# A change to a kernel

A Trainium2 kernel in raw Bass. Each change is traced through the code before it is run; then its result is given, and at the end why.

## The inputs

From the reference program:

~~~python
kernel_name = 'mk_early_fusion_d1_tok_img256_r4_c5a8d3'
~~~

The reference program's inputs, by name, type and shape:

~~~text
x: float32 [4, 64, 128, 64]
txt: float32 [4, 128, 64]
L0_tok_W: float32 [64, 1152]
L0_attn_W_in: float32 [128, 64]
L0_attn_conv_w: float32 [64, 1, 4]
L0_attn_conv_b: float32 [64]
L0_attn_W_bc: float32 [128, 64]
L0_attn_b_bc: float32 [128]
L0_attn_W_lam: float32 [64, 64]
L0_attn_b_lam: float32 [64]
L0_attn_A: float32 [64, 64]
L0_attn_W_out: float32 [64, 64]
L0_ffn_Wq_pk: float32 [64, 512]
L0_ffn_pk_keys: float32 [2, 64, 8, 32]
L0_ffn_Wq: float32 [64, 512]
L0_ffn_keys_table: float32 [32768, 64]
L0_ffn_values_table: float32 [32768, 64]
L0_ffn_Wo: float32 [512, 64]
~~~

## The kernel

This version passes the check below. Parts that the changes do not touch are left out, as marked.

~~~python
from contextlib import ExitStack
import numpy as np
import concourse.bass as bass
from concourse import mybir
F32 = mybir.dt.float32
U32 = mybir.dt.uint32
ALU = mybir.AluOpType
ACT = mybir.ActivationFunctionType
AX = mybir.AxisListType
P = 128
BATCH, CHANNELS, TIME, VARS = 4, 64, 128, 64
PATCH, STRIDE = 16, 8
PATCHES = TIME // STRIDE
FREQS = PATCH // 2 + 1
DIM = 64
TEXT = 128
TOKENS = VARS * PATCHES
LEN = TOKENS + TEXT
TILES = LEN // P
STATE = 64
TAPS = 4
PAIRS = STATE // 2
CHUNKS = 3
CH = LEN // CHUNKS
UNITS = CHUNKS * PAIRS
LAG = 4
HEADS = 8
KEYS = 64
TOP = 16
FOLDED = TOP // 2
KEYDIM = 32
ROW = 2 * DIM
LIMITS = [TOP // (a + 1) for a in range(TOP)]
PLACES = [sum(LIMITS[:a]) for a in range(TOP)]
CANDS = sum(LIMITS)
LOWEST = float(np.finfo(np.float32).min)
MASKED = -1e30
LN_EPS = 1e-5
DECAY_EPS = 1e-6
NORMS = [("in", 0), ("in", 1), ("out", 0), ("in", 2), ("out", 1), ("out", 2)]
PICKS = 4
CREDIT = 2
RANK_STEPS = 25
TICKS = ((5, 5, 4, 4), (5, 5, 4, 0), (4, 4, 4, 4), (4, 4, 4, 4), (0, 0, 0, 0),
         (0, 4, 4, 4), (4, 4, 4, 3), (3, 3, 3, 0), (0, 0, 0, 0))
FOLLOWING = {
# ... lines 47 to 54 left out
def attended(t, s):
    if s:
        return t, s - 1
    return (t - 1, HEADS // 2 - 1) if t else None
def stages(kind):
# ... lines 60 to 79 left out
    for t in range(TILES):
        for s in range(HEADS // 2):
# ... lines 82 to 88 left out
            for stage in FOLLOWING.get((t, s), ()):
                if ahead or stage[0] == "out" and stage[1]:
                    yield stage
        if ahead or t + 2 < TILES:
            yield "sim", t + 2, 0
    yield "step", TILES - 1, (HEADS // 2, range(0))
    yield "finish", TILES - 1, 0
    yield "close", TILES - 1, 0
def wide_steps(kind):
    out = ["weff", "wcomb"] if kind == "first" else []
    for name, a, s in stages(kind):
        if name == "tok":
            out += [("tok", a)]
        elif name == "front":
            out += [("in", a, ("mean", "var", "proj", "gates")[s])]
        elif name == "out" and s:
            out += [("out", a, ("mean", "var")[s - 1])]
        elif name == "sim":
            out += [("sim", a)]
        elif name == "step" and attended(a, s[0]):
            t, pair = attended(a, s[0])
            out += [(what, t, h) for h in (2 * pair, 2 * pair + 1) for what in ("score", "turned")]
    return out
def small_steps(kind, filled):
    out = []
    for name, a, s in stages(kind):
        if name == "query":
            out += [("q", a), ("res", a)]
        elif name == "out" and s == 0:
            out += [("out", a)]
        elif name == "step" and s[0] < HEADS // 2:
            s = s[0]
            out += [] if filled else [("kv", a, 2 * s), ("kv", a, 2 * s + 1)]
            out += [("keys", a, s)]
    return out
class Count:
    def __init__(self, sem, lists):
        self.sem = sem
        self.at = {kind: {key: i for i, key in enumerate(steps)} for kind, steps in lists.items()}
        self.first, self.turn = len(lists["first"]), len(lists["turn"])
    def before(self, kind, b, key):
        i = self.at[kind][key]
        return i if kind == "first" else b * self.turn + (self.first + i)
    def after(self, kind, b, key):
        i = self.at[kind][key] + 1 if key else 0
        return i if kind == "first" else b * self.turn + (self.first + i)
def program(nc, x, text, text_t, w_tok, dft, w_in, conv_w, conv_b, w_bc, b_bc, w_lam, b_lam, decay, w_out,
            w_qpk, keys, w_q, tables, w_o, ident_d, fold_d, causal_d, out):
    kinds = ("first", "turn", "last")
    with ExitStack() as ctx:
        def sb(name, shape, dt=F32):
            return ctx.enter_context(nc.sbuf_tensor(name, shape, dt))
        def ps(name, shape):
            return ctx.enter_context(nc.psum_tensor(name, shape, F32))
        def sem(name):
            return ctx.enter_context(nc.semaphore(name))
# ... lines 145 to 188 left out
        def ring(first, n):
            return [arena[:, (first + i) * CH:(first + i + 1) * CH] for i in range(n)]
# ... lines 191 to 193 left out
        sims = sb("sims", [P, 2 * HEADS, KEYS])
        top_v = sb("top_v", [P, 2 * HEADS, TOP])
        top_i = sb("top_i", [P, 2 * HEADS, TOP], U32)
        idx1 = sb("idx1", [P, HEADS, TOP])
        cand = sb("cand", [P, HEADS, CANDS])
        cand_i = sb("cand_i", [P, HEADS, CANDS])
        best = sb("best", [P, HEADS, TOP])
        best_at = sb("best_at", [P, HEADS, TOP], U32)
        hot = sb("hot", [P, 2, TOP, CANDS])
        row_f = sb("row_f", [P, HEADS, TOP])
        expo = sb("expo", [P, HEADS, TOP])
        zsum = sb("zsum", [P, HEADS])
        zinv = sb("zinv", [P, HEADS])
        row_i = sb("row_i", [P, 3, HEADS * TOP], U32)
        weight = sb("weight", [P, 3, HEADS, TOP])
        rows = sb("rows", [P, HEADS, TOP, ROW])
        vals = sb("vals", [P, TILES, HEADS, DIM])
        k_nat = sb("k_nat", [P, 2, DIM])
# ... lines 212 to 221 left out
        out_s = sb("out_s", [P, DIM])
        rows_flat = rows[:].rearrange("p h j r -> p (h j r)")
        w18 = rows_flat[0:2 * FREQS, 0:DIM * CHANNELS].rearrange("r (o c) -> r o c", o=DIM)
        wqpk_s = rows_flat[0:KEYDIM, 4096:5120].rearrange("d (g i) -> d g i", i=DIM)
# ... lines 226 to 235 left out
        wide_drained = Count(sem("wide_drained"), {k: wide_steps(k) for k in kinds})
        small_filled = Count(sem("small_filled"), {k: small_steps(k, True) for k in kinds})
        small_drained = Count(sem("small_drained"), {k: small_steps(k, False) for k in kinds})
        squared = sem("squared")
        log_ready = sem("log_ready")
        inv_ready = sem("inv_ready")
        newton = sem("newton")
        normed = sem("normed")
        convolved = sem("convolved")
        u_copied = sem("u_copied")
        sig_exp = sem("sig_exp")
        sig_step = sem("sig_step")
        lam_ready = sem("lam_ready")
        lam2_ready = sem("lam2_ready")
        z_log = sem("z_log")
        picked = sem("picked")
        z_ready = sem("z_ready")
        b_ready = sem("b_ready")
        c_ready = sem("c_ready")
        bu_ready = sem("bu_ready")
        scaled = sem("scaled")
        scanned = sem("scanned")
        carried = sem("carried")
        cy_ready = sem("cy_ready")
        y_summed = sem("y_summed")
        gated = sem("gated")
        h1_copied = sem("h1_copied")
        rank_step = sem("rank_step")
        shifted = sem("shifted")
        expo_ready = sem("expo_ready")
        row_i_ready = sem("row_i_ready")
        weight_ready = sem("weight_ready")
        gathered = [sem(f"gathered{h}") for h in range(HEADS)]
        weighted = sem("weighted")
        halved = sem("halved")
        rows_summed = [sem(f"rows_summed{h}") for h in range(HEADS)]
        max_ready = sem("max_ready")
        o_filled = sem("o_filled")
        o_inv = sem("o_inv")
        o_normed = sem("o_normed")
        o_turned = sem("o_turned")
        o_t_ready = sem("o_t_ready")
        fin_filled = sem("fin_filled")
        out_ready = sem("out_ready")
        stored = sem("stored")
        loads = [
            (ident[:], ident_d), (fold[:], fold_d), (causal[:], causal_d), (dft_s[:], dft),
            (w18, w_tok), (wqpk_s, w_qpk), (keys_s, keys),
            (win[:, 0, :], w_in[:, 0:DIM]), (win[:, 1, :], w_in[:, DIM:]), (win[:, 2, :], w_in[:, DIM:]),
            (cw[0:DIM, :], conv_w), (cw[DIM:P, :], conv_w), (cb[0:DIM, :], conv_b), (cb[DIM:P, :], conv_b),
            (wbc[:], w_bc), (bbc[:], b_bc), (wlam[:, 0, :], w_lam), (wlam[:, 1, :], w_lam),
            (blam[0:DIM, :], b_lam), (blam[DIM:P, :], b_lam), (wout, w_out), (raw_a, decay),
            (wq[:], w_q), (wo[:], w_o),
        ]
        def ring_free(eng, s, value):
            if not isinstance(value, int) or value > 0:
                eng.wait_ge(s, value)
        def plain(eng):
            eng.sem_inc(passed, 1)
        def norm_of(i, where, c):
            return len(NORMS) * i + NORMS.index((where, c))
        def cols_of(c):
            return slice(c * CH, (c + 1) * CH)
        def tick_batch(b, v):
            return (b, v) if v < UNITS + LAG else (b + 1, v - UNITS - LAG)
        block = ctx.enter_context(nc.Block())
        @block.sync
        def _(sync):
            for dst, src in loads:
                sync.dma_start(dst, src).then_inc(weights_in, 16)
            def load_half(kind, b, i, half):
# ... lines 307 to 317 left out
                else:
                    last = 64 - STRIDE
                    sync.dma_start(x2[CHANNELS:P, 0:last, :],
                                   x[i, :, lo + STRIDE:TIME, :]).then_inc(x_in[1], 16)
                    sync.dma_start(x2[CHANNELS:P, last:64, :],
                                   x[i, :, TIME - 1:TIME, :].broadcast_to([CHANNELS, STRIDE, VARS])
                                   ).then_inc(x_in[1], 16)
            def store(b, t):
                sync.wait_ge(out_ready, TILES * b + t + 1 + CREDIT)
                sync.dma_start(out[b, t * P:(t + 1) * P, :], out_s[:]).then_inc(stored, 16)
# ... lines 328 to 339 left out
        def _(pool):
# ... lines 341 to 345 left out
            def gather(b):
                for t in range(TILES):
                    g = TILES * b + t
                    pool.wait_ge(row_i_ready, g + 1)
                    for h in range(HEADS):
                        pool.wait_ge(rows_summed[h], g + CREDIT)
                        plain(pool)
                        for j in range(TOP):
                            at = h * TOP + j
                            nc.gpsimd.indirect_dma_start(
                                rows[:, h, j, :], None, tables,
                                bass.IndirectOffsetOnAxis(ap=row_i[:, t % 3, at:at + 1], axis=0),
                            ).then_inc(gathered[h], 16)
            with pool.Fori(0, BATCH - 1) as b:
                gather(b)
            gather(BATCH - 1)
        @block.scalar
        def _(act):
            nc.scalar.preload_act_table_set(EXP_AND_LN)
            act.wait_ge(weights_in, 16 * len(loads))
            act.wait_ge(wide_filled.sem, wide_filled.after("first", 0, "weff"))
            nc.scalar.copy(w_eff[:].rearrange("p k o -> p (k o)"), wide_flat[:, 0:512]).then_inc(wide_drained.sem, 1)
            act.wait_ge(wide_filled.sem, wide_filled.after("first", 0, "wcomb"))
            nc.scalar.copy(wcomb[:], wide_flat[0:DIM, 0:1024]).then_inc(wide_drained.sem, 1)
            act.wait_ge(set_up, 2)
            nc.scalar.activation(sp[1], sp[0], ACT.Exp).then_inc(spread, 1)
            act.wait_ge(set_up, SETUP_STEPS)
            def full(kind, b, key):
                act.wait_ge(wide_filled.sem, wide_filled.after(kind, b, key))
            def inverse_root(kind, b, i, where, c):
                n = norm_of(i, where, c)
                full(kind, b, (where, c, "var"))
                nc.scalar.activation(sq, wide[0:DIM, 0, 0:CH], ACT.Ln, bias=ln_eps[0:DIM, :]).then_inc(log_ready, 1)
                act.wait_ge(log_ready, n + 1)
                nc.scalar.activation(sq, sq, ACT.Exp, scale=-0.5).then_inc(inv_ready, 1)
            def tok(kind, b, i, half):
                full(kind, b, ("tok", half))
                if half == 0:
                    ring_free(act, h1_copied, CHUNKS * i)
                dst = h_t[:, 0:TOKENS].rearrange("o (v n) -> o n v", n=PATCHES)[:, 8 * half:8 * half + 8, :]
                src = wide[0:DIM, 0, :].rearrange("o (n v) -> o n v", v=VARS)
                nc.scalar.copy(dst, src).then_inc(wide_drained.sem, 1)
# ... lines 388 to 402 left out
            def tick(i, u):
                if u >= UNITS:
                    return
                c, p = divmod(u, PAIRS)
                done = UNITS * i + u
                s = sig[:, c * CH:(c + 1) * CH]
                if p == 0:
                    act.wait_ge(sig_step, 2 * (CHUNKS * i + c) + 2)
                ring_free(act, c_ready, done - PICKS + 1)
                nc.scalar.copy(pick[u % PICKS][:], fold[:, 2 * p:2 * p + 2].unsqueeze(2).broadcast_to([P, 2, DIM])
                               ).then_inc(picked, 1)
                ring_free(act, scanned, done - 2)
                nc.scalar.activation(lam_r[u % 3], s, ACT.Exp, scale=coef[:, p:p + 1]).then_inc(lam_ready, 1)
                ring_free(act, scaled, done - 1)
                nc.scalar.activation(z_r[u % 2], s, ACT.Exp, scale=coef2[:, p:p + 1]).then_inc(lam2_ready, 1)
                act.wait_ge(lam2_ready, done + 1)
                nc.scalar.activation(z_r[u % 2], z_r[u % 2], ACT.Ln, bias=one_eps[:], scale=-1.0
                                     ).then_inc(z_log, 1)
                act.wait_ge(z_log, done + 1)
                nc.scalar.activation(z_r[u % 2], z_r[u % 2], ACT.Exp, scale=0.5).then_inc(z_ready, 1)
            def out_of_scan(kind, b, i, c, part):
                if part == 2:
                    inverse_root(kind, b, i, "out", c)
                    act.wait_ge(normed, norm_of(i, "out", c) + 1)
                    nc.scalar.copy(h1_t[:, cols_of(c)], h_t[:, cols_of(c)]).then_inc(h1_copied, 1)
            def query(kind, b, t):
                act.wait_ge(small_filled.sem, small_filled.after(kind, b, ("q", t)))
                nc.scalar.mul(q_t[:].rearrange("p a t -> p (a t)"), small[:], DIM ** -0.5
                              ).then_inc(small_drained.sem, 1)
                act.wait_ge(small_filled.sem, small_filled.after(kind, b, ("res", t)))
                act.wait_ge(out_ready, TILES * b + t - 1 + CREDIT)
                nc.scalar.copy(res[:, t % 3, :], small[:, 0:DIM]).then_inc(small_drained.sem, 1)
            def sim(kind, b, t, g):
                full(kind, b, ("sim", t))
                ring_free(act, rank_step, RANK_STEPS * g)
                nc.scalar.copy(sims[:].rearrange("p g k -> p (g k)"), wide_flat[:, 0:1024]
                               ).then_inc(wide_drained.sem, 1)
            def exponentials(g):
                act.wait_ge(shifted, g + 1)
                ring_free(act, weight_ready, g)
                nc.scalar.activation(expo[:], best[:], ACT.Exp).then_inc(expo_ready, 1)
            def exponential_row(g, t, h):
                act.wait_ge(max_ready, HEADS * g + h + 1)
                nc.scalar.activation(prob[:, 0:(t + 1) * P], wide_flat[:, 0:(t + 1) * P], ACT.Exp,
                                     bias=nmax[:, h:h + 1], accum_out=rsum[:, h:h + 1]
                                     ).then_inc(wide_drained.sem, 1)
            def turned_copy(kind, b, t, h):
                full(kind, b, ("turned", t, h))
                n = (t + 1) * P
                nc.scalar.copy(prob_t[:, 0:n], wide_flat[:, 0:n]).then_inc(wide_drained.sem, 1)
            def row_copy(g, t, h):
                act.wait_ge(rows_summed[h], g + 1 + CREDIT)
                nc.scalar.copy(vals[:, t, h, :], small[:, DIM:ROW])
                nc.scalar.copy(k_nat[:, h % 2, :], small[:, 0:DIM]).then_inc(small_drained.sem, 1)
            def step(kind, b, t, s, ticks):
                g = TILES * b + t
                attending, summing = attended(t, s), s < HEADS // 2
                tt, pair = attending or (None, 0)
                old, new = (2 * pair, 2 * pair + 1), (2 * s, 2 * s + 1)
                def scan(k):
                    if k < len(ticks):
                        tick(*tick_batch(b, ticks[k]))
                if attending:
                    exponential_row(TILES * b + tt, tt, old[0])
                scan(0)
                if attending:
                    turned_copy(kind, b, tt, old[0])
                if summing:
                    row_copy(g, t, new[0])
                scan(1)
                if attending:
                    exponential_row(TILES * b + tt, tt, old[1])
                if summing:
                    row_copy(g, t, new[1])
                    act.wait_ge(small_filled.sem, small_filled.after(kind, b, ("keys", t, s)))
                    nc.scalar.copy(k_t[:, s, t * P:(t + 1) * P], small[:, 0:P]).then_inc(small_drained.sem, 1)
                scan(2)
                if attending:
                    turned_copy(kind, b, tt, old[1])
                scan(3)
                scan(4)
                if s == 2 and (kind == "turn" or t + 1 < TILES):
                    exponentials(g + 1)
            def finish(g):
                act.wait_ge(o_turned, g + 1)
                nc.scalar.copy(o_t[:].rearrange("p c t -> p (c t)"), attn[:]).then_inc(o_t_ready, 1)
            def turn(kind, b):
                for name, a, n in stages(kind):
                    i = b if kind == "first" or name == "out" and a else b + 1
                    if name == "tok":
                        tok(kind, b, i, a)
                    elif name == "front":
                        front(kind, b, i, a, n)
                    elif name == "ticks":
                        for v in n:
                            tick(0, v)
                    elif name == "out":
                        out_of_scan(kind, b, i, a, n)
                    elif name == "query":
                        query(kind, b, a)
                    elif name == "sim":
                        sim(kind, b, a, TILES * b + a)
                    elif name == "rank" and n == 3:
                        exponentials(0)
                    elif name == "step":
                        step(kind, b, a, *n)
                    elif name == "finish":
                        finish(TILES * b + a)
            turn("first", 0)
            with act.Fori(0, BATCH - 1) as b:
                turn("turn", b)
            turn("last", BATCH - 1)
        @block.vector
        def _(dve):
# ... lines 517 to 522 left out
            def step(ins):
                count[0] += 1
                ins.then_inc(set_up, 1)
                dve.wait_ge(set_up, count[0])
            step(nc.vector.tensor_scalar(sp[0], raw_a, -1.0, None, ALU.mult))
            step(nc.vector.tensor_tensor(sp[0], sp[0], raw_a, ALU.min))
            dve.wait_ge(spread, 1)
            step(nc.vector.tensor_scalar(sp[2], sp[1], 2.0, None, ALU.add))
            step(nc.vector.reciprocal(sp[2], sp[2]))
            step(nc.vector.tensor_tensor(sp[1], sp[1], sp[2], ALU.mult))
            step(nc.vector.tensor_tensor(sp[2], sp[1], sp[1], ALU.mult))
            step(nc.vector.tensor_scalar(sp[3], sp[2], 1.0 / SERIES[0], None, ALU.mult))
            for k in SERIES[1:]:
                step(nc.vector.scalar_tensor_tensor(sp[3], sp[3], 1.0 / k, sp[2], ALU.add, ALU.mult))
            step(nc.vector.scalar_tensor_tensor(sp[3], sp[3], 1.0, sp[1], ALU.add, ALU.mult))
            step(nc.vector.tensor_scalar(sp[0], raw_a, 0.0, None, ALU.max))
            step(nc.vector.scalar_tensor_tensor(sp[3], sp[3], 2.0, sp[0], ALU.mult, ALU.add))
            step(nc.vector.tensor_scalar(coef[:], sp[3], -8.0, None, ALU.mult))
            step(nc.vector.tensor_scalar(coef2[:], sp[3], -16.0, None, ALU.mult))
            step(nc.vector.tensor_scalar(nblam[:], blam[:], -1.0, None, ALU.mult))
            assert count[0] == SETUP_STEPS
            dve.wait_ge(pos_ready, 2)
            def full(kind, b, key):
                dve.wait_ge(wide_filled.sem, wide_filled.after(kind, b, key))
            def centre(kind, b, i, where, c):
                full(kind, b, (where, c, "mean"))
                ring_free(dve, normed, norm_of(i, where, c))
                nc.vector.tensor_tensor(xc, h_t[:, cols_of(c)], wide[0:DIM, 0, 0:CH], ALU.subtract
                                        ).then_inc(wide_drained.sem, 1)
                dve.wait_ge(wide_drained.sem, wide_drained.after(kind, b, (where, c, "mean")))
                nc.vector.tensor_tensor(sq, xc, xc, ALU.mult).then_inc(squared, 1)
            def scale(kind, b, i, where, c, dst):
                n = norm_of(i, where, c)
                full(kind, b, (where, c, "var"))
                dve.wait_ge(inv_ready, n + 1)
                nc.vector.tensor_tensor(rr, sq, sq, ALU.mult).then_inc(newton, 1)
                dve.wait_ge(newton, 3 * n + 1)
                nc.vector.scalar_tensor_tensor(rr, wide[0:DIM, 0, 0:CH], LN_EPS, rr, ALU.add, ALU.mult
                                               ).then_inc(wide_drained.sem, 1)
                dve.wait_ge(wide_drained.sem, wide_drained.after(kind, b, (where, c, "var")))
                nc.vector.tensor_scalar(rr, rr, -0.5, 1.5, ALU.mult, ALU.add).then_inc(newton, 1)
                dve.wait_ge(newton, 3 * n + 2)
                nc.vector.tensor_tensor(rr, rr, sq, ALU.mult).then_inc(newton, 1)
                dve.wait_ge(newton, 3 * n + 3)
                nc.vector.tensor_tensor(dst, xc, rr, ALU.mult).then_inc(normed, 1)
            def front(kind, b, i, c, part):
                done = CHUNKS * i + c
# ... lines 570 to 574 left out
                elif part == 2:
                    dve.wait_ge(u_copied, done + 1)
                    lo = c * CH
                    nc.vector.tensor_scalar(u_t[:, cols], upad[:, lo:lo + CH], cw[:, 0:1], cb[:, 0:1],
                                            ALU.mult, ALU.add).then_inc(convolved, 1)
                    for k in range(1, TAPS):
                        dve.wait_ge(convolved, TAPS * done + k)
                        nc.vector.scalar_tensor_tensor(u_t[:, cols], upad[:, lo + k:lo + k + CH], cw[:, k:k + 1],
                                                       u_t[:, cols], ALU.mult, ALU.add).then_inc(convolved, 1)
                else:
                    dve.wait_ge(sig_exp, done + 1)
# ... lines 586 to 590 left out
            def tick(i, v):
                u = v - 1
                if 0 <= u < UNITS:
                    c = u // PAIRS
                    done = UNITS * i + u
                    dve.wait_ge(b_ready, done + 1)
                    ring_free(dve, scanned, done - 2)
                    nc.vector.tensor_tensor(v_r[u % 3], bwide[:, 0:CH], u_t[:, c * CH:(c + 1) * CH],
                                            ALU.mult).then_inc(bu_ready, 1)
                u = v - 4
                if 0 <= u < UNITS:
                    p = u % PAIRS
                    done = UNITS * i + u
                    dve.wait_ge(scanned, done + 1)
                    nc.vector.tensor_copy(carry[:, p:p + 1], hs_r[u % 2][:, CH - 1:CH]).then_inc(carried, 1)
                    dve.wait_ge(c_ready, done + 1)
                    ring_free(dve, y_summed, done - 1)
                    nc.vector.tensor_tensor(cy_r[u % 2], hs_r[u % 2], cwide[:, 0:CH], ALU.mult
                                            ).then_inc(cy_ready, 1)
                u = v - 2
                if 0 <= u < UNITS:
                    done = UNITS * i + u
                    dve.wait_ge(bu_ready, done + 1)
                    dve.wait_ge(z_ready, done + 1)
                    nc.vector.tensor_tensor(v_r[u % 3], z_r[u % 2], v_r[u % 3], ALU.mult).then_inc(scaled, 1)
                u = v - 3
                if 0 <= u < UNITS:
                    c, p = divmod(u, PAIRS)
                    done = UNITS * i + u
                    dve.wait_ge(scaled, done + 1)
                    dve.wait_ge(lam_ready, done + 1)
                    start = 0.0
                    if c:
                        start = carry[:, p:p + 1]
                        dve.wait_ge(carried, UNITS * i + u - PAIRS + 1)
                    ring_free(dve, cy_ready, done - 1)
                    nc.vector.tensor_tensor_scan(hs_r[u % 2], lam_r[u % 3], v_r[u % 3], start,
                                                 ALU.mult, ALU.add).then_inc(scanned, 1)
            def out_of_scan(kind, b, i, c, part):
                cols = cols_of(c)
                if part == 0:
                    dve.wait_ge(y_summed, UNITS * i + (c + 1) * PAIRS)
                    nc.vector.tensor_tensor(gy, gate[:, cols], ysum[DIM:P, 0:CH], ALU.mult).then_inc(gated, 1)
                    dve.wait_ge(small_filled.sem, small_filled.after(kind, b, ("out", c)))
                    nc.vector.tensor_tensor(h_t[:, cols], h_t[:, cols], small[0:DIM, 0:CH], ALU.add
                                            ).then_inc(small_drained.sem, 1)
                elif part == 1:
                    centre(kind, b, i, "out", c)
                else:
                    scale(kind, b, i, "out", c, xn_t[:, cols])
            def rank(kind, b, t, g, piece):
                first = RANK_STEPS * g + RANK_AT[piece]
                count = [0]
                def after(ins):
                    count[0] += 1
                    ins.then_inc(rank_step, 1)
                    dve.wait_ge(rank_step, first + count[0])
                    plain(dve)
                RANK_PIECES[piece](kind, b, t, g, after)
                assert count[0] == RANK_AT[piece + 1] - RANK_AT[piece], (piece, count)
            groups = range(2 * HEADS)
            def first_eight(kind, b, t, g, after):
                dve.wait_ge(wide_drained.sem, wide_drained.after(kind, b, None if kind != "first" and t == 1 else ("sim", t)))
                plain(dve)
                for q in groups:
                    last = nc.vector.max(top_v[:, q, 0:8], sims[:, q, :])
                after(last)
                for q in groups:
                    nc.vector.max_index(top_i[:, q, 0:8], top_v[:, q, 0:8], sims[:, q, :])
                for q in groups:
                    last = nc.vector.match_replace(sims[:, q, :], top_v[:, q, 0:8], sims[:, q, :], LOWEST)
                after(last)
            def pairs(dst, first, second):
                for a in range(5):
                    m, o = LIMITS[a], PLACES[a]
                    nc.vector.tensor_tensor(dst[:, :, o:o + m], second[:, :, 0:m],
                                            first[:, :, a:a + 1].broadcast_to([P, HEADS, m]), ALU.add)
                o = PLACES[5]
                nc.vector.tensor_tensor(
                    dst[:, :, o:o + 6].rearrange("p h (a c) -> p h a c", c=2),
                    second[:, :, 0:2].unsqueeze(2).broadcast_to([P, HEADS, 3, 2]),
                    first[:, :, 5:8].unsqueeze(3).broadcast_to([P, HEADS, 3, 2]), ALU.add)
                return nc.vector.tensor_tensor(dst[:, :, PLACES[8]:], first[:, :, 8:],
                                               second[:, :, 0:1].broadcast_to([P, HEADS, 8]), ALU.add)
            def next_eight(kind, b, t, g, after):
                for q in groups:
                    last = nc.vector.max(top_v[:, q, 8:16], sims[:, q, :])
                after(last)
                for q in groups:
                    last = nc.vector.max_index(top_i[:, q, 8:16], top_v[:, q, 8:16], sims[:, q, :])
                after(last)
                after(nc.vector.tensor_scalar(idx1[:], top_i[:, HEADS:, :], float(KEYS), None, ALU.mult))
                pairs(cand[:], top_v[:, 0:HEADS, :], top_v[:, HEADS:, :])
                after(pairs(cand_i[:], top_i[:, 0:HEADS, :], idx1[:]))
            def best_pairs(kind, b, t, g, after):
                for h in range(HEADS):
                    last = nc.vector.max(best[:, h, 0:8], cand[:, h, :])
                after(last)
                for h in range(HEADS):
                    nc.vector.max_index(best_at[:, h, 0:8], best[:, h, 0:8], cand[:, h, :])
                for h in range(HEADS):
                    last = nc.vector.match_replace(cand[:, h, :], best[:, h, 0:8], cand[:, h, :], LOWEST)
                after(last)
                for h in range(HEADS):
                    last = nc.vector.max(best[:, h, 8:16], cand[:, h, :])
                after(last)
                for h in range(HEADS):
                    last = nc.vector.max_index(best_at[:, h, 8:16], best[:, h, 8:16], cand[:, h, :])
                after(last)
                ring_free(dve, weight_ready, g)
                after(nc.vector.tensor_copy(zinv[:], best[:, :, 0]))
                nc.vector.tensor_tensor(best[:], best[:], zinv[:].unsqueeze(2).broadcast_to([P, HEADS, TOP]),
                                        ALU.subtract).then_inc(shifted, 1)
            def row_numbers(ks, after):
                for k in ks:
                    two = slice(2 * k, 2 * k + 2)
                    shape = [P, 2, TOP, CANDS]
                    after(nc.vector.tensor_tensor(
                        hot[:], best_at[:, two, :].unsqueeze(3).broadcast_to(shape),
                        place[:].unsqueeze(1).unsqueeze(1).broadcast_to(shape), ALU.is_equal))
                    after(nc.vector.tensor_tensor(
                        hot[:], hot[:], cand_i[:, two, :].unsqueeze(2).broadcast_to(shape), ALU.mult))
                    after(nc.vector.tensor_reduce(row_f[:, two, :], hot[:], AX.X, ALU.add))
            def rows_0(kind, b, t, g, after):
                row_numbers((0,), after)
            def rows_1(kind, b, t, g, after):
                row_numbers((1, 2), after)
            def rows_2(kind, b, t, g, after):
                row_numbers((3,), after)
                nc.vector.tensor_tensor(row_i[:, t % 3, :].rearrange("p (h j) -> p h j", j=TOP), row_f[:],
                                        head_base[:].unsqueeze(2).broadcast_to([P, HEADS, TOP]), ALU.add
                                        ).then_inc(row_i_ready, 1)
            def softmax(kind, b, t, g, after):
                dve.wait_ge(expo_ready, g + 1)
                after(nc.vector.tensor_reduce(zsum[:], expo[:], AX.X, ALU.add))
                after(nc.vector.reciprocal(zinv[:], zsum[:]))
                nc.vector.tensor_tensor(weight[:, t % 3, :, :], expo[:],
                                        zinv[:].unsqueeze(2).broadcast_to([P, HEADS, TOP]), ALU.mult
                                        ).then_inc(weight_ready, 1)
            RANK_PIECES = (first_eight, next_eight, best_pairs, rows_0, rows_1, rows_2, softmax)
            RANK_AT = (0, 2, 6, 11, 14, 20, 23, 25)
            assert RANK_AT[-1] == RANK_STEPS
            def step(kind, b, t, s, ticks):
                g = TILES * b + t
                def scan(k):
                    if k < len(ticks):
                        tick(*tick_batch(b, ticks[k]))
                def weigh(h):
                    dve.wait_ge(weight_ready, g + 1)
                    dve.wait_ge(gathered[h], 16 * TOP * (g + 1))
                    nc.vector.tensor_tensor(rows[:, h, :, :], rows[:, h, :, :],
                                            weight[:, t % 3, h, :].unsqueeze(2).broadcast_to([P, TOP, ROW]),
                                            ALU.mult).then_inc(weighted, 1)
                    dve.wait_ge(weighted, HEADS * g + h + 1)
                    nc.vector.tensor_tensor(rows[:, h, 0:FOLDED, :], rows[:, h, 0:FOLDED, :],
                                            rows[:, h, FOLDED:TOP, :], ALU.add).then_inc(halved, 1)
                ranking = s < 4 and (kind == "turn" or t + 1 < TILES)
                attending = attended(t, s)
                tt, pair = attending or (None, 0)
                if attending:
                    row_max(kind, b, tt, 2 * pair)
                scan(0)
                if s < HEADS // 2:
                    weigh(2 * s)
                if s == 1 and t:
                    close(g - 1, t - 1)
                scan(1)
                if s < HEADS // 2:
                    weigh(2 * s + 1)
                if ranking:
                    rank(kind, b, t + 1, g + 1, 2 * s)
                if attending:
                    row_max(kind, b, tt, 2 * pair + 1)
                scan(2)
                if ranking and s < 3:
                    rank(kind, b, t + 1, g + 1, 2 * s + 1)
                scan(3)
                scan(4)
            def row_max(kind, b, t, h):
                full(kind, b, ("score", t, h))
                nc.vector.tensor_reduce(nmax[:, h:h + 1], wide_flat[:, 0:(t + 1) * P], AX.X, ALU.max,
                                        negate=True).then_inc(max_ready, 1)
            def finish(g):
                dve.wait_ge(o_filled, g + 1)
                dve.wait_ge(o_normed, g + CREDIT)
                nc.vector.reciprocal(rinv[:], rsum[:]).then_inc(o_inv, 1)
                dve.wait_ge(o_inv, g + 1)
                nc.vector.tensor_tensor(o_n[:], attn[:].rearrange("p (h d) -> p h d", d=DIM),
                                        rinv[:].unsqueeze(2).broadcast_to([P, HEADS, DIM]), ALU.mult
                                        ).then_inc(o_normed, 1)
            def close(g, t):
                dve.wait_ge(fin_filled, g + 1)
                dve.wait_ge(stored, 16 * (g + CREDIT))
                nc.vector.tensor_tensor(out_s[:], res[:, t % 3, :], attn[:, 0:DIM], ALU.add).then_inc(out_ready, 1)
            def turn(kind, b):
                for name, a, n in stages(kind):
                    i = b if kind == "first" or name == "out" and a else b + 1
                    if name == "front":
                        front(kind, b, i, a, n)
                    elif name == "ticks":
                        for v in n:
                            tick(0, v)
                    elif name == "out":
                        out_of_scan(kind, b, i, a, n)
                    elif name == "rank":
                        for piece in (2 * n, 2 * n + 1)[:1 + (n < 3)]:
                            rank(kind, b, a, a, piece)
                    elif name == "step":
                        step(kind, b, a, *n)
                    elif name == "finish":
                        finish(TILES * b + a)
                    elif name == "close":
                        close(TILES * b + a, a)
            dve.sem_inc(o_normed, CREDIT)
            dve.sem_inc(out_ready, CREDIT)
            turn("first", 0)
            with dve.Fori(0, BATCH - 1) as b:
                turn("turn", b)
            turn("last", BATCH - 1)
        @block.tensor
        def _(pe):
# ... lines 812 to 824 left out
            def free_wide(kind, b, key):
                pe.wait_ge(wide_drained.sem, wide_drained.before(kind, b, key))
                plain(pe)
            def free_small(kind, b, key):
                pe.wait_ge(small_drained.sem, small_drained.before(kind, b, key))
                plain(pe)
            def project(bank, parts, lhs, rhs):
                return nc.tensor.matmul(wide[parts, bank, 0:CH], lhs, rhs, start=True, stop=True)
            def mean_of(kind, b, i, where, c):
                free_wide(kind, b, (where, c, "mean"))
                project(0, slice(0, DIM), mean_w[:], h_t[:, cols_of(c)]).then_inc(wide_filled.sem, 1)
            def variance_of(kind, b, i, where, c):
                pe.wait_ge(squared, norm_of(i, where, c) + 1)
                free_wide(kind, b, (where, c, "var"))
                project(0, slice(0, DIM), mean_w[:], sq).then_inc(wide_filled.sem, 1)
            def tok(kind, b, i, half):
                pe.wait_ge(x_in[half], (32 + 16 * half) * (i + 1))
                free_wide(kind, b, ("tok", half))
                for k in range(STRIDE):
                    mm = nc.tensor.matmul(wide[0:DIM, 0, :], w_eff[:, k, :], x2[:, k:64:STRIDE, :],
                                          start=(k == 0), stop=(k == STRIDE - 1))
                mm.then_inc(wide_filled.sem, 1)
            def front(kind, b, i, c, part):
# ... lines 848 to 859 left out
                else:
# ... lines 861 to 865 left out
                    plain(pe)
            def spread_state(dst, rows, u, c):
                return nc.tensor.matmul(dst[:, 0:CH], pick[u % PICKS][rows, :, :].rearrange("p a b -> p (a b)"),
                                        bc_t[rows, c * CH:(c + 1) * CH], start=True, stop=True)
            def tick(i, v):
                if v < UNITS:
                    ring_free(pe, bu_ready, UNITS * i + v)
                    pe.wait_ge(picked, UNITS * i + v + 1)
                    plain(pe)
                    spread_state(bwide, slice(0, STATE), v, v // PAIRS).then_inc(b_ready, 1)
                u = v - 3
                if 0 <= u < UNITS:
                    ring_free(pe, cy_ready, UNITS * i + u)
                    plain(pe)
                    spread_state(cwide, slice(STATE, P), u, u // PAIRS).then_inc(c_ready, 1)
                u = v - LAG
                if u >= 0:
                    c, p = divmod(u, PAIRS)
                    pe.wait_ge(cy_ready, UNITS * i + u + 1)
                    if p == 0:
                        ring_free(pe, gated, CHUNKS * i + c)
                    nc.tensor.matmul(ysum[DIM:P, 0:CH], fold[:], cy_r[u % 2], start=(p == 0),
                                     stop=(p == PAIRS - 1)).then_inc(y_summed, 1)
            def out_of_scan(kind, b, i, c, part):
                if part == 0:
                    pe.wait_ge(gated, CHUNKS * i + c + 1)
                    free_small(kind, b, ("out", c))
                    nc.tensor.matmul(small[0:DIM, 0:CH], wout, gy, start=True, stop=True
                                     ).then_inc(small_filled.sem, 1)
                elif part == 1:
                    pe.wait_ge(small_drained.sem, small_drained.after(kind, b, ("out", c)))
                    mean_of(kind, b, i, "out", c)
                else:
                    variance_of(kind, b, i, "out", c)
            def query(kind, b, t):
                pe.wait_ge(normed, norm_of(b, "out", t // 3) + 1)
                free_small(kind, b, ("q", t))
                tile = slice(t * P, (t + 1) * P)
                for hp in range(HEADS // 2):
                    mm = nc.tensor.matmul(small[:, hp * P:(hp + 1) * P], wq[:, hp * P:(hp + 1) * P],
                                          xn_t[:, tile], start=True, stop=True)
                mm.then_inc(small_filled.sem, 1)
                pe.wait_ge(h1_copied, CHUNKS * b + t // 3 + 1)
                free_small(kind, b, ("res", t))
                nc.tensor.transpose(small[:, 0:DIM], h1_t[:, tile], ident[DIM:P, DIM:P]
                                    ).then_inc(small_filled.sem, 1)
            def sim(kind, b, t, i):
                pe.wait_ge(normed, norm_of(i, "out", t % TILES // 3) + 1)
                free_wide(kind, b, ("sim", t))
                for n in range(2):
                    mm = nc.tensor.matmul(wide[:, n, :], xn_t[:, (t % TILES) * P:(t % TILES + 1) * P],
                                          wcomb[:, n * 512:(n + 1) * 512], start=True, stop=True)
                mm.then_inc(wide_filled.sem, 1)
            def scores(kind, b, t, h):
                hp, half = h // 2, DIM * (h % 2)
                free_wide(kind, b, ("score", t, h))
                n = (t + 1) * P
                for lo in range(0, n, 512):
                    hi = min(lo + 512, n)
                    mm = nc.tensor.matmul(wide_flat[:, lo:hi], q_t[half:half + DIM, hp, :],
                                          k_t[half:half + DIM, hp, lo:hi], start=True, stop=(hi < n))
                nc.tensor.matmul(wide_flat[:, n - P:n], ident[:], causal[:], start=False, stop=True
                                 ).then_inc(wide_filled.sem, 1)
            def turned(kind, b, t, h):
                free_wide(kind, b, ("turned", t, h))
                for j in range(t + 1):
                    mm = nc.tensor.transpose(wide_flat[:, j * P:(j + 1) * P], prob[:, j * P:(j + 1) * P], ident[:])
                mm.then_inc(wide_filled.sem, 1)
            def attend(kind, b, t, h):
                pe.wait_ge(wide_drained.sem, wide_drained.after(kind, b, ("turned", t, h)))
                if h == 0:
                    pe.wait_ge(out_ready, TILES * b + t + CREDIT)
                for j in range(t + 1):
                    mm = nc.tensor.matmul(attn[:, h * DIM:(h + 1) * DIM], prob_t[:, j * P:(j + 1) * P],
                                          vals[:, j, h, :], start=(j == 0), stop=(j == t))
                if h == HEADS - 1:
                    mm.then_inc(o_filled, 1)
            def row_sum(kind, b, t, h):
                pe.wait_ge(halved, HEADS * (TILES * b + t) + h + 1)
                free_small(kind, b, ("kv", t, h))
                for j in range(FOLDED):
                    mm = nc.tensor.matmul(small[:, 0:ROW], ident[:], rows[:, h, j, :], start=(j == 0),
                                          stop=(j == FOLDED - 1))
                mm.then_inc(rows_summed[h], 1)
            def step(kind, b, t, s, ticks):
                attending, summing = attended(t, s), s < HEADS // 2
                tt, pair = attending or (None, 0)
                old, new = (2 * pair, 2 * pair + 1), (2 * s, 2 * s + 1)
                def scan(k):
                    if k < len(ticks):
                        tick(*tick_batch(b, ticks[k]))
                if attending:
                    pe.wait_ge(small_drained.sem, small_drained.after(kind, b, ("keys", tt, pair)))
                    scores(kind, b, tt, old[0])
                scan(0)
                if attending:
                    turned(kind, b, tt, old[0])
                if summing:
                    row_sum(kind, b, t, new[0])
                if attending:
                    scores(kind, b, tt, old[1])
                scan(1)
                if attending:
                    attend(kind, b, tt, old[0])
                if summing:
                    row_sum(kind, b, t, new[1])
                    free_small(kind, b, ("keys", t, s))
                    nc.tensor.transpose(small[:, 0:P], k_nat[:].rearrange("p h d -> p (h d)"), ident[:]
                                        ).then_inc(small_filled.sem, 1)
                if attending:
                    turned(kind, b, tt, old[1])
                scan(2)
                scan(3)
                scan(4)
                if attending:
                    attend(kind, b, tt, old[1])
            def finish(g):
                pe.wait_ge(o_normed, g + 1 + CREDIT)
                for c in range(HEADS // 2):
                    mm = nc.tensor.transpose(attn[:, c * P:(c + 1) * P],
                                             o_n[:].rearrange("p h d -> p (h d)")[:, c * P:(c + 1) * P], ident[:])
                mm.then_inc(o_turned, 1)
                pe.wait_ge(o_t_ready, g + 1)
                for c in range(HEADS // 2):
                    mm = nc.tensor.matmul(attn[:, 0:DIM], o_t[:, c, :], wo[:, c, :], start=(c == 0),
                                          stop=(c == HEADS // 2 - 1))
                mm.then_inc(fin_filled, 1)
            def turn(kind, b):
                for name, a, n in stages(kind):
                    i = b if kind == "first" or name == "out" and a else b + 1
                    if name == "tok":
                        tok(kind, b, i, a)
                    elif name == "front":
                        front(kind, b, i, a, n)
                    elif name == "ticks":
                        for v in n:
                            tick(0, v)
                    elif name == "out":
                        out_of_scan(kind, b, i, a, n)
                    elif name == "query":
                        query(kind, b, a)
                    elif name == "sim":
                        sim(kind, b, a, b + a // TILES)
                    elif name == "step":
                        step(kind, b, a, *n)
# ... lines 1011 to 1015 left out
            with pe.Fori(0, BATCH - 1) as b:
                turn("turn", b)
            turn("last", BATCH - 1)
EXP_AND_LN = "natural_log_exp_and_others"
SERIES = (17, 15, 13, 11, 9, 7, 5, 3)
SETUP_STEPS = 12 + len(SERIES)
def dft_table():
    angle = 2 * np.pi * np.arange(FREQS)[:, None] * np.arange(PATCH)[None, :] / PATCH
    return (np.concatenate([np.cos(angle), -np.sin(angle)]) / np.sqrt(PATCH)).astype(np.float32)
def kernel(**inputs):
# ... lines 1026 to 1029 left out
    arrays = {
# ... lines 1031 to 1050 left out
        "fold_d": np.tile(np.eye(DIM, dtype=np.float32), (2, 1)),
# ... lines 1052 to 1055 left out
    args = {k[3:]: nc.dram_tensor(k, v.shape, mybir.dt.from_np(v.dtype), kind="ExternalInput").ap()
            for k, v in arrays.items()}
    args["out"] = nc.dram_tensor("out", (BATCH, LEN, DIM), F32, kind="ExternalOutput").ap()
# ... lines 1059 to 1062 left out
~~~

## The check

Each version is built for the chip and then run in the instruction-level simulator with its race detector on. The run must end, and the outputs must be finite and agree with the reference within bounds. A version can fail by a data race, a semaphore race, a deadlock, NaN or inf, wrong values, a read of memory that it has not written, or a refusal by the build. The simulator fills memory that was never written with NaN and refuses most reads of bytes that still belong to an earlier tile.

## Change 1, to the kernel above

~~~diff
--- before.py
+++ after.py
@@ -266,7 +266,8 @@
         row_i_ready = sem("row_i_ready")
         weight_ready = sem("weight_ready")
         gathered = [sem(f"gathered{h}") for h in range(HEADS)]
-        weighted = sem("weighted")
+        weighted_even = sem("weighted_even")
+        weighted_odd = sem("weighted_odd")
         halved = sem("halved")
         rows_summed = [sem(f"rows_summed{h}") for h in range(HEADS)]
         max_ready = sem("max_ready")
@@ -450,6 +451,12 @@
                 full(kind, b, ("turned", t, h))
                 n = (t + 1) * P
                 nc.scalar.copy(prob_t[:, 0:n], wide_flat[:, 0:n]).then_inc(wide_drained.sem, 1)
+            def weigh(g, t, h):
+                act.wait_ge(weight_ready, g + 1)
+                act.wait_ge(gathered[h], 16 * TOP * (g + 1))
+                for j in range(TOP):
+                    last = nc.scalar.mul(rows[:, h, j, :], rows[:, h, j, :], weight[:, t % 3, h, j:j + 1])
+                last.then_inc(weighted_odd, 1)
             def row_copy(g, t, h):
                 act.wait_ge(rows_summed[h], g + 1 + CREDIT)
                 nc.scalar.copy(vals[:, t, h, :], small[:, DIM:ROW])
@@ -462,25 +469,25 @@
                 def scan(k):
                     if k < len(ticks):
                         tick(*tick_batch(b, ticks[k]))
+                scan(0)
                 if attending:
                     exponential_row(TILES * b + tt, tt, old[0])
-                scan(0)
-                if attending:
                     turned_copy(kind, b, tt, old[0])
+                scan(1)
                 if summing:
+                    weigh(g, t, new[1])
                     row_copy(g, t, new[0])
-                scan(1)
+                scan(2)
                 if attending:
                     exponential_row(TILES * b + tt, tt, old[1])
                 if summing:
                     row_copy(g, t, new[1])
                     act.wait_ge(small_filled.sem, small_filled.after(kind, b, ("keys", t, s)))
                     nc.scalar.copy(k_t[:, s, t * P:(t + 1) * P], small[:, 0:P]).then_inc(small_drained.sem, 1)
-                scan(2)
+                scan(3)
+                scan(4)
                 if attending:
                     turned_copy(kind, b, tt, old[1])
-                scan(3)
-                scan(4)
                 if s == 2 and (kind == "turn" or t + 1 < TILES):
                     exponentials(g + 1)
             def finish(g):
@@ -740,32 +747,34 @@
                     dve.wait_ge(gathered[h], 16 * TOP * (g + 1))
                     nc.vector.tensor_tensor(rows[:, h, :, :], rows[:, h, :, :],
                                             weight[:, t % 3, h, :].unsqueeze(2).broadcast_to([P, TOP, ROW]),
-                                            ALU.mult).then_inc(weighted, 1)
-                    dve.wait_ge(weighted, HEADS * g + h + 1)
+                                            ALU.mult).then_inc(weighted_even, 1)
+                def halve(h):
+                    dve.wait_ge((weighted_even, weighted_odd)[h % 2], HEADS // 2 * g + h // 2 + 1)
                     nc.vector.tensor_tensor(rows[:, h, 0:FOLDED, :], rows[:, h, 0:FOLDED, :],
                                             rows[:, h, FOLDED:TOP, :], ALU.add).then_inc(halved, 1)
                 ranking = s < 4 and (kind == "turn" or t + 1 < TILES)
                 attending = attended(t, s)
                 tt, pair = attending or (None, 0)
-                if attending:
-                    row_max(kind, b, tt, 2 * pair)
                 scan(0)
-                if s < HEADS // 2:
-                    weigh(2 * s)
-                if s == 1 and t:
-                    close(g - 1, t - 1)
-                scan(1)
-                if s < HEADS // 2:
-                    weigh(2 * s + 1)
                 if ranking:
                     rank(kind, b, t + 1, g + 1, 2 * s)
                 if attending:
+                    row_max(kind, b, tt, 2 * pair)
+                scan(1)
+                if s < HEADS // 2:
+                    weigh(2 * s)
+                    halve(2 * s)
+                if s == 1 and t:
+                    close(g - 1, t - 1)
+                scan(2)
+                if s < HEADS // 2:
+                    halve(2 * s + 1)
+                if attending:
                     row_max(kind, b, tt, 2 * pair + 1)
-                scan(2)
+                scan(3)
+                scan(4)
                 if ranking and s < 3:
                     rank(kind, b, t + 1, g + 1, 2 * s + 1)
-                scan(3)
-                scan(4)
             def row_max(kind, b, t, h):
                 full(kind, b, ("score", t, h))
                 nc.vector.tensor_reduce(nmax[:, h:h + 1], wide_flat[:, 0:(t + 1) * P], AX.X, ALU.max,
@@ -958,13 +967,14 @@
                     pe.wait_ge(small_drained.sem, small_drained.after(kind, b, ("keys", tt, pair)))
                     scores(kind, b, tt, old[0])
                 scan(0)
+                scan(1)
                 if attending:
                     turned(kind, b, tt, old[0])
                 if summing:
                     row_sum(kind, b, t, new[0])
                 if attending:
                     scores(kind, b, tt, old[1])
-                scan(1)
+                scan(2)
                 if attending:
                     attend(kind, b, tt, old[0])
                 if summing:
@@ -974,7 +984,6 @@
                                         ).then_inc(small_filled.sem, 1)
                 if attending:
                     turned(kind, b, tt, old[1])
-                scan(2)
                 scan(3)
                 scan(4)
                 if attending:
~~~

### Trace

1. The diff, hunk by hunk.
 - Semaphores: `weighted` is replaced by `weighted_even` and `weighted_odd`.
 - Scalar, new `weigh(g, t, h)`: 16 in-place `nc.scalar.mul` on `rows[:, h, j, :]` with `weight[:, t % 3, h, j:j + 1]`. It waits on `weight_ready` and `gathered[h]`; the last multiply increments `weighted_odd`.
 - Scalar `step`: `scan(0)` goes ahead of `exponential_row(old[0])`, `scan(1)` now follows `turned_copy(old[0])`, `weigh(new[1])` precedes `row_copy(new[0])`, `scan(2)` moves up, and `scan(3)`, `scan(4)` precede `turned_copy(old[1])`.
 - Vector `step`: `weigh` is split into `weigh` and `halve`; the odd head is only halved; both `rank` calls, `row_max` and the scans are reordered.
 - Tensor `step`: `scan(1)` moves ahead of `turned(old[0])`, and `scan(2)` ahead of `attend(old[0])`.

2. Semaphore counts. Is the wait in `halve` the right number? It is `HEADS // 2 * g + h // 2 + 1`. For g=0, h=0 it is 1, and for h=7 it is 4. For g=1, h=1 it is 5. Each semaphore gains 4 per tile (even from vector h=0,2,4,6; odd from scalar h=1,3,5,7). The numbers agree, and each semaphore has a single incrementing engine. `halved` still rises in head order 0,1,2,..., as `row_sum` needs with `HEADS * (TILES * b + t) + h + 1`.

3. Is one increment after 16 scalar multiplies enough? The Trainium skill, in the PSUM page, states that the scalar queue is strict FIFO, and engine-attached updates fire on completion. The 16 slices are disjoint, so no multiply reads another's output; the last one is the last in the queue. This closes for the simple order of the queue.

4. Who else touches `rows[:, h]` for odd h? The gather writes it, and `act.wait_ge(gathered[h], 16 * TOP * (g + 1))` covers all 16 DMAs. Vector `halve` waits for `weighted_odd`, tensor `row_sum` for `halved`, and the next gather for `rows_summed[h]`. The chain is closed from scalar write to next DMA write.

5. Could `weight[:, t % 3]` be overwritten while scalar reads it? `softmax` for t+3 uses the same slot, in vector step t+2, s=3. By then vector has passed `halve(7)` of tile t, which waits on `weighted_odd`. With TILES = 1152/128 = 9, 9 % 3 = 0 keeps the slots in turn across batches. Closed.

6. Is the multiply operand legal? `weight[..., j:j + 1]` is a `[128, 1]` fp32 SBUF column. The ScalarE page of the Trainium skill allows a per-partition pointer for scale. Whether `nc.scalar.mul` takes it by that name is not shown; nothing printed argues against it.

7. Scan sizes, needed for the order check. UNITS = 3 * 32 = 96 and LAG = 4, so a batch has 100 ticks. The `TICKS` rows sum to 18+14+16+16+0+12+15+9+0 = 100. The lines that turn them into the `ticks` of a step are left out; the row entries read as ticks per (t, s), so t=0, s=1 would have 5 and most others 4. `scan(k)` runs one tick, `ticks[k]`.

8. Step t=0, s=0: `attended(0, 0)` is None, so nothing attends. Tensor: scan(0), scan(1), `row_sum(0)`, scan(2). Scalar: scan(0), scan(1), `weigh(1)`, `row_copy(0)`, scan(2). Vector: scan(0), rank, scan(1), weigh and halve of head 0, scan(2), `halve(1)`. Scalar's `row_copy(0)` needs tensor `row_sum(0)`, which needs vector `halve(0)`; all of these sit between scan(1) and scan(2) on their engines. No cycle here.

9. Step t=0, s=1: `attended(0, 1)` gives (0, 0), so `old` = (0, 1). Each engine's order up to the second scan:
 - Tensor: `scores(0)`, scan(0), scan(1), `turned(0)`.
 - Vector: scan(0), `rank`, `row_max(0)`, scan(1).
 - Scalar: scan(0), `exponential_row(0)`, `turned_copy(0)`, scan(1).

 Does tensor's scan(1) depend on something that scalar does only after `turned_copy(0)`? Call the tick v. Tensor runs `pe.wait_ge(picked, UNITS * i + v + 1)` whenever v < UNITS. The only increment of `picked` is the scalar `nc.scalar.copy(pick[u % PICKS][:], ...).then_inc(picked, 1)` inside scalar `tick` for u = v, once per unit, in unit order. So tensor needs scalar's tick v itself, with no lookahead: before it, `picked` stands at UNITS*i + v.

10. What holds scalar before that tick? `turned_copy` begins with `full(kind, b, ("turned", t, h))`, a wait on `wide_filled` for the value after turned head 0. That increment comes from `mm.then_inc(wide_filled.sem, 1)` at the end of tensor `turned`, now issued after scan(1). Could another increment of `wide_filled` satisfy it? Tensor's fills follow the `wide_steps` list, where score and turned of one head are adjacent. The printed sources of later fills are also behind scan(1) on the tensor queue. None can arrive early.

11. Does any unit avoid this? The wait is skipped only for v >= UNITS, i.e. the 4 lag ticks of a batch, or when `ticks` has fewer than 2 entries. With rows such as (5, 5, 4, 4) and (4, 4, 4, 4), the attending steps have ordinary ticks in scan(1). Taking v=42 as an illustration: tensor waits for `picked` = 96i + 43; scalar has done tick 41, so `picked` is 96i + 42, and scalar waits for `turned(0)`. Both wait for ever. Vector cannot break it, since it increments neither `picked` nor `wide_filled`. The exact v depends on left-out lines, but any v < 96 behaves alike.

12. Was the earlier order free of this? Previously tensor ran scan(0), `turned(0)`, ..., scan(1), and scalar ran scan(0), `turned_copy(0)`, ..., scan(1). Both put turned before the second scan. The change moved tensor's scan(1) ahead of `turned` but left scalar's after `turned_copy`, so the crossing is new.

13. The remaining moves, briefly. For `old[1]`, tensor runs `turned(1)` before scan(3), and scalar runs scan(3), scan(4) and then `turned_copy(1)`; tensor does not need the copy until `attend(1)` after scan(4). That side agrees. scan(2) precedes `row_sum(new[1])` on tensor and `row_copy(new[1])` on scalar, also consistent.

14. Weighing up: the data and count checks of the new weighing close through `weighted_odd` and `gathered`. The tensor and scalar queues wait on each other at the first attending step with two ordinary ticks, independent of timing. A hang is forecast, ahead of any output comparison.

Verdict before the run: it deadlocks (chance of passing: 3 in 100).

### Result

The version deadlocked.

~~~text
DeadlockException: Deadlock detected!
simulate(): machine quiescent with 9 timeline(s) still parked — deadlock:
  Core 0: ACT waits for PE, PE waits for ACT.
  The program has branches, so an instruction said to be still to come may never run.
  Core 0: ACT is stuck at I-8039 (TensorCopy, kernel.py:453): wide_filled (Sem108) is 21 and must be >= 22. PE I-22902 (Matmult, kernel.py:936) adds 1 on each pass of its loop, and PE is stuck in that loop at I-22918; 327 more instructions would add to it.
  Core 0: PE is stuck at I-22918 (EventSemaphore, just before kernel.py:877): picked (Sem124) is 42 and must be >= 43. ACT I-7904 (TensorCopy, kernel.py:413) adds 1 on each pass of its loop, and ACT is stuck in that loop at I-8039; 155 more instructions would add to it.
  Core 0: SP is stuck at I-30297 (FusedRegOps, just before kernel.py:328): out_ready (Sem167) is 2 and must be >= 3. DVE I-14916 (TensorTensor, kernel.py:793) would add 1, but comes 461 instructions after I-14215, where DVE is stuck; 17 more instructions would add to it.
  Core 0: PL is stuck at I-647 (RegisterAlu, just before kernel.py:356): row_i_ready (Sem139) is 1 and must be >= 2. DVE I-14435 (TensorTensor, kernel.py:727) would add 1, but comes 131 instructions after I-14215, where DV
~~~

## Trying a fix

Steps 9 to 11 found it: PE's scan(1) needs `picked` 43 and sees 42, while ACT's `turned_copy` needs `wide_filled` 22 and sees 21. ACT must run scan(1) before that copy; this keeps PE's new early scan(1) and leaves `weigh` alone. The message's tail is cut.

~~~diff
--- before.py
+++ after.py
@@ -473,6 +473,7 @@
                 if attending:
                     exponential_row(TILES * b + tt, tt, old[0])
+                scan(1)
+                if attending:
                     turned_copy(kind, b, tt, old[0])
-                scan(1)
                 if summing:
                     weigh(g, t, new[1])
~~~

Scalar's scan(1) now needs only tensor's scan(0) and vector's scan(1), whose `row_max` reads scores filled before scan(0). The score is still drained before `turned`, so the order of `wide_drained` stays. Later crossings agree: `row_copy(new[0])` and `scores(old[1])` precede scan(2), and `turned(old[1])` precedes scan(3). No count changes. The risk is a race hidden behind the hang, in the weighing shared by two engines or in left-out lines; both look small. Chance of passing: 90 in 100.

The patched version passed the check.

The run confirms that the hang is gone and no other failure shows in the simulator; the patched version was not run on a chip. The patch cures the cycle and keeps the change's other moves; `turned_copy(old[0])` now queues behind a tick. "must" holds only while PE keeps its early scan(1). "needs only" omits `act.wait_ge(sig_step, ...)` at `p == 0`. No other printed place shows the slip.

## Why change 1 failed

The rule comes from the code and the message: an engine's stream is taken in order, so a wait holds everything behind it, including an increment that another engine needs. Before the change both Tensor and Scalar put their work on `turned` ahead of the second scan, so neither queue crossed the other.

A chip would hang too: the Trainium skill's page on debugging hangs lists an unsatisfiable set of semaphore waits among the causes. That is not run.

The trace in hindsight. Steps 9 and 10 decided the verdict, and both hold. Step 7's "most others 4" overstates: 17 of the 36 `TICKS` entries are 4 and 11 are 0, and nothing later rests on it.

Step 7's assignment of `TICKS` entries to steps rested on left-out lines. Step 6 left open whether `nc.scalar.mul` takes a `[128, 1]` operand. The patched version keeps that code, so the build and simulator accept it; a chip is not run. Step 3's reading of strict FIFO as completion order goes beyond the page's wording; the race detector accepted it in the patched version, which settles nothing about a chip. Step 13's account of the later moves agrees with the passing run.

To carry over. When software-pipelined work such as a scan tick is moved past a produce or consume step on one engine, lay the queues of both engines side by side and check that no wait inside the moved block needs an increment that the other engine makes only after a wait on work now behind that block.
